# A change to a kernel

A Trainium2 kernel in Tile for eight cores. Each change is traced through the code before it is run; then its result is given, and at the end why.

## The inputs

From the reference program:

~~~python
kernel_name = 'mk_conv_attn_hybrid_d2_conv_nchw128_340f67'
~~~

The reference program's inputs, by name, type and shape, before any split over the cores:

~~~text
x: bfloat16 [8, 128, 64, 64]
L0_conv_W_in: bfloat16 [128, 512]
L0_conv_conv_w: bfloat16 [256, 2]
L0_conv_conv_b: bfloat16 [256]
L0_conv_W_x: bfloat16 [256, 40]
L0_conv_W_dt: bfloat16 [8, 256]
L0_conv_b_dt: bfloat16 [256]
L0_conv_A_log: bfloat16 [256, 16]
L0_conv_D: bfloat16 [256]
L0_conv_W_out: bfloat16 [256, 128]
L0_conv_gn_gamma: bfloat16 [128]
L0_conv_gn_beta: bfloat16 [128]
L1_attn_W1: bfloat16 [256, 16]
L1_attn_b1: bfloat16 [16]
L1_attn_w2: bfloat16 [16, 1]
L1_attn_b2: bfloat16 [1]
L1_ffn_gate_w: bfloat16 [64, 128]
L1_ffn_gate_b: bfloat16 [64]
L1_ffn_weight1: bfloat16 [64, 129, 512]
L1_ffn_weight2: bfloat16 [64, 513, 128]
~~~

## The kernel

This version passes the check below. Parts that the changes do not touch are left out, as marked.

~~~python
import numpy as np
import concourse.bass as bass
import concourse.tile as tile
from concourse import mybir
from concourse.kernels.custom_comms.mesh import (
    tile_mesh_allgather_device,
    tile_mesh_alltoall_device,
)
BF = mybir.dt.bfloat16
F32 = mybir.dt.float32
ALU = mybir.AluOpType
AF = mybir.ActivationFunctionType
GROUPS8 = [list(range(8))]
L = 4096
LN2_50 = 34.657359027997264
# ... lines 16 to 22 left out
def _tables():
    ident = np.eye(128, dtype=np.float32)
    upper = np.triu(np.ones((128, 128), np.float32), 1)
    grp = np.kron(np.eye(4), np.ones((32, 32))).astype(np.float32) / (32.0 * L)
# ... lines 27 to 31 left out
    return ident, upper, grp, signs
class _Act:
# ... lines 34 to 38 left out
    def _after(self, ins, first):
        info = mybir.DependencyInfo(mybir.DependencyClass.NoSync, mybir.DependencyReason.DATA)
        self.tc.add_manual_dep(ins.ins, first.ins.name, info, reason="act table order")
    def activation(self, *args, **kw):
        i = self.sc.activation(*args, **kw)
        if self.load is not None:
            self._after(i, self.load)
        self.since.append(i)
        return i
    def table(self, name):
        load = self.sc.preload_act_table_set(name)
        for i in self.since:
            self._after(load, i)
        if self.load is not None and not self.since:
            self._after(load, self.load)
        self.load, self.since = load, []
def kernel(tc: tile.TileContext, ins: dict, outs: list) -> None:
    nc = tc.nc
    V, G, T = nc.vector, nc.gpsimd, nc.tensor
    S = _Act(tc)
    out = outs[0]
    ident_np, upper_np, grp_np, signs_np = _tables()
    ident_d = nc.inline_tensor(ident_np, name="ident_tab")
    upper_d = nc.inline_tensor(upper_np, name="upper_tab")
    grp_d = nc.inline_tensor(grp_np, name="grp_tab")
    signs_d = nc.inline_tensor(signs_np, name="signs_tab")
    bc_dram = nc.dram_tensor("bc_scratch", [32, 2, 2048], BF)
    with tc.tile_pool(name="outer", bufs=1) as op:
        xt = op.tile([128, L + 2], BF, name="xt")
        o_sb = op.tile([128, L], F32, name="o_sb")
        ident = op.tile([128, 128], F32, name="ident")
        identb = op.tile([128, 128], BF, name="identb")
        upper = op.tile([128, 128], BF, name="upper")
        grp = op.tile([128, 128], F32, name="grp")
# ... lines 73 to 78 stand in the diff
            nc.sync.dma_start(out=xt[:, 2 + 1024 * i : 2 + 1024 * (i + 1)], in_=xin[:, 1024 * i : 1024 * (i + 1)])
        S.dma_start(out=ident[:], in_=ident_d[:, :])
        S.dma_start(out=grp[:], in_=grp_d[:, :])
        G.dma_start(out=identb[:], in_=ident_d[:, :])
        G.dma_start(out=upper[:], in_=upper_d[:, :])
        V.memset(ones16[:], 1.0)
        def col(ap):
            return ap.rearrange("(p o) -> p o", o=1)
        with (
            tc.tile_pool(name="mam", bufs=1) as mp,
            tc.tile_pool(name="mw", bufs=2) as mw,
            tc.tile_pool(name="mw3", bufs=3) as mw3,
            tc.tile_pool(name="bcp", bufs=5) as bcp,
            tc.tile_pool(name="tmpp", bufs=1) as tmpp,
        ):
# ... lines 94 to 109 left out
            S.dma_start(out=win[:], in_=ins["L0_conv_W_in"][:, :])
            S.dma_start(out=cw[:], in_=ins["L0_conv_conv_w"].rearrange("d k -> (d k)").rearrange("(o f) -> o f", o=1).partition_broadcast(128))
            S.dma_start(out=wx[:], in_=ins["L0_conv_W_x"].rearrange("(h p) n -> p h n", p=128))
            S.dma_start(out=wdt[:], in_=ins["L0_conv_W_dt"][:, :])
            S.dma_start(out=wout[:], in_=ins["L0_conv_W_out"].rearrange("(h p) n -> p h n", p=128))
            S.dma_start(out=alogb[:], in_=ins["L0_conv_A_log"].rearrange("(h p) n -> p h n", p=128))
            for i, k in enumerate(("L0_conv_conv_b", "L0_conv_b_dt", "L0_conv_D")):
                for h in range(2):
                    G.dma_start(out=smallb[:, 2 * i + h : 2 * i + h + 1], in_=col(ins[k][128 * h : 128 * (h + 1)]))
            G.dma_start(out=smallb[:, 6:7], in_=col(ins["L0_conv_gn_gamma"][:]))
            G.dma_start(out=smallb[:, 7:8], in_=col(ins["L0_conv_gn_beta"][:]))
            V.tensor_copy(small[:], smallb[:])
            V.tensor_copy(gam[:], small[:, 6:8])
            bdt30 = mp.tile([128, 2], F32, name="bdt30")
            c30 = mp.tile([128, 1], F32, name="c30")
            V.tensor_scalar(bdt30[:], small[:, 2:4], -1.0, 30.0, op0=ALU.mult, op1=ALU.add)
            V.memset(c30[:], 30.0)
            cwv = cw[:].rearrange("p (d k) -> p d k", k=2)
            V.tensor_tensor(w0[:], win[:, 0:256], cwv[:, :, 0], op=ALU.mult)
            V.tensor_tensor(w1[:], win[:, 0:256], cwv[:, :, 1], op=ALU.mult)
            for h in range(2):
# ... lines 131 to 136 stand in the diff
                    for p in range(2):
                        for h in range(2):
                            ps = pps.tile([128, 1024], F32, name="pj")
                            for q in range(2):
                                ks = slice(1024 * half + 512 * q, 1024 * half + 512 * (q + 1))
                                pv = prv[:, ks, 1] if p == 0 else cur[:, ks, 0]
                                T.matmul(ps[:, 512 * q : 512 * q + 512], w1[:, 128 * h : 128 * h + 128], cur[:, ks, p], start=True, stop=False)
                                T.matmul(ps[:, 512 * q : 512 * q + 512], w0[:, 128 * h : 128 * h + 128], pv, start=False, stop=True)
                            S.activation(xh[:, h, p, 1024 * half : 1024 * half + 1024], ps[:], AF.Silu, bias=small[:, h : h + 1])
                    for p in range(2):
                        ps = pps.tile([128, 1024], F32, name="pj")
                        for q in range(2):
                            ks = slice(1024 * half + 512 * q, 1024 * half + 512 * (q + 1))
                            for h in range(2):
                                T.matmul(ps[0:40, 512 * q : 512 * q + 512], wx[:, h, :], xh[:, h, p, ks], start=(h == 0), stop=(h == 1))
                        V.tensor_copy(xd[:, p, 1024 * half : 1024 * half + 1024], ps[0:40, :])
                    hs = slice(1024 * half, 1024 * half + 1024)
                    nc.sync.dma_start(out=bc_dram[:, :, hs], in_=xd[8:40, :, hs])
                for p in range(2):
                    for h in range(2):
                        for half in range(2):
                            ps = pps.tile([128, 1024], F32, name="pj")
                            for q in range(2):
# ... lines 160 to 165 stand in the diff
            with (
                tc.tile_pool(name="psq", bufs=4, space=bass.MemoryType.PSUM) as psq,
                tc.tile_pool(name="psy", bufs=1, space=bass.MemoryType.PSUM) as psy,
            ):
                ch = {}
                it = {}
                def bcast(ap):
                    return ap.unsqueeze(1).to_broadcast([128, 2, 512])
                def prep_mm(c, h, p):
                    d = ch.setdefault(c, {})
                    ks = slice(512 * c, 512 * c + 512)
# ... lines 177 to 184 left out
                    T.matmul(ps[:], wdt[:, 128 * h : 128 * h + 128], xd[0:8, p, ks], start=True, stop=True)
                    S.activation(d["dt"][:, h, p, :], ps[:], AF.Identity, bias=small[:, 2 + h : 3 + h])
                    S.activation(tmp[:, p, :], ps[:], AF.Relu, scale=-1.0, bias=bdt30[:, h : h + 1])
                def prep_act(c, h):
                    tmp = ch[c]["tmp"]
                    S.activation(tmp[:], tmp[:], AF.Exp, scale=-1.0, bias=c30[:])
                    S.activation(tmp[:], tmp[:], AF.Ln, bias=1.0)
                def prep_dt(c, h):
                    d = ch[c]
                    ks = slice(512 * c, 512 * c + 512)
                    V.tensor_tensor(d["dt"][:, h, :, :], d["dt"][:, h, :, :], d["tmp"][:], op=ALU.max)
                    G.tensor_tensor(d["u"][:, h, :, :], d["dt"][:, h, :, :], xh[:, h, :, ks], op=ALU.mult)
                    G.tensor_tensor(d["dts"][:, h, :], d["dt"][:, h, 0, :], d["dt"][:, h, 1, :], op=ALU.add)
                def prep_cb1(c):
                    d = ch[c]
                    ks = slice(512 * c, 512 * c + 512)
# ... lines 201 to 204 left out
                    G.tensor_tensor(cbp[:], bc16[:, 0, :], bc16[:, 1, :], op=ALU.mult)
                def prep_cb2(c):
                    d = ch[c]
                    ps = psq.tile([128, 512], F32, name="q")
                    T.matmul(ps[:], ones16[:], d["cbp"][:], start=True, stop=True)
                    d["wcb"] = wcb = mw.tile([128, 2, 512], BF, name="wcb")
                    for h in range(2):
                        V.tensor_tensor(wcb[:, h, :], ps[:], d["u"][:, h, 0, :], op=ALU.mult)
# ... lines 213 to 225 left out
                def load(i):
                    c, n = divmod(i, 16)
                    ks = slice(512 * c, 512 * c + 512)
                    d = it[i] = {}
                    d["bc"] = bc = bcp.tile([128, 2, 2, 512], BF, name="bc")
                    for z in range(2):
                        nc.sync.dma_start(out=bc[:, z, :, :], in_=bc_dram[16 * z + n : 16 * z + n + 1, :, ks].partition_broadcast(128))
                def exps(i):
# ... lines 234 to 237 left out
                    for h in range(2):
                        S.activation(d["a"][:, h, :, :], k["dt"][:, h, :, :], AF.Exp, scale=aneg[:, h, n : n + 1])
                        S.activation(d["P"][:, h, :], k["dts"][:, h, :], AF.Exp, scale=aneg[:, h, n : n + 1])
                def b_even(i):
                    d, k = it[i], ch[i // 16]
                    d["be"] = mw3.tile([128, 2, 512], BF, name="be")
                    V.tensor_tensor(d["be"][:], k["u"][:, :, 0, :], bcast(d["bc"][:, 0, 0, :]), op=ALU.mult)
                def b_odd(i):
                    d, k = it[i], ch[i // 16]
                    d["bo"] = mw3.tile([128, 2, 512], BF, name="bo")
                    G.tensor_tensor(d["bo"][:], k["u"][:, :, 1, :], bcast(d["bc"][:, 0, 1, :]), op=ALU.mult)
# ... lines 249 to 279 left out
                def ge_op(i):
                    d = it[i]
                    d["ge"] = mw.tile([128, 2, 512], BF, name="ge")
                    V.tensor_tensor(d["ge"][:], d["ca"][:], d["H"][:, :, 0:512], op=ALU.mult)
                def go_op(i):
                    d = it[i]
                    d["go"] = mw.tile([128, 2, 512], BF, name="go")
                    G.tensor_tensor(d["go"][:], d["H"][:, :, 1:513], bcast(d["bc"][:, 1, 1, :]), op=ALU.mult)
                def y_mm(i):
                    c, n = divmod(i, 16)
                    ks = slice(512 * c, 512 * c + 512)
                    d, k = it[i], ch[c]
                    if n == 0:
                        k["ye"] = psy.tile([128, 2, 512], F32, name="ye")
                        k["yo"] = psy.tile([128, 2, 512], F32, name="yo")
                        for h in range(2):
                            T.matmul(k["ye"][:, h, :], diagd[:, h, :], xh[:, h, 0, ks], start=True, stop=False)
                            T.matmul(k["ye"][:, h, :], identb[:], k["wcb"][:, h, :], start=False, stop=False)
                            T.matmul(k["yo"][:, h, :], diagd[:, h, :], xh[:, h, 1, ks], start=True, stop=False)
                    for h in range(2):
                        T.matmul(k["ye"][:, h, :], identb[:], d["ge"][:, h, :], start=False, stop=(n == 15))
                    for h in range(2):
                        T.matmul(k["yo"][:, h, :], identb[:], d["go"][:, h, :], start=False, stop=(n == 15))
                    del it[i]
                def gate(c):
                    k = ch[c]
                    ks = slice(512 * c, 512 * c + 512)
                    k["yg"] = mw.tile([128, 2, 2, 512], BF, name="yg")
                    V.tensor_tensor(k["yg"][:, :, 0, :], k["ye"][:], sz[:, :, 0, ks], op=ALU.mult)
                    V.tensor_tensor(k["yg"][:, :, 1, :], k["yo"][:], sz[:, :, 1, ks], op=ALU.mult)
                def proj(c, p):
                    k = ch[c]
                    ps = psq.tile([128, 512], F32, name="q")
                    for h in range(2):
                        T.matmul(ps[:], wout[:, h, :], k["yg"][:, h, p, :], start=(h == 0), stop=(h == 1))
                    ov = o_sb[:, 1024 * c : 1024 * c + 1024].rearrange("c (k p) -> c p k", p=2)
                    j = 2 * c + p
                    S.activation(ov[:, p, :], ps[:], AF.Identity, accum_out=gstat[:, 0, j : j + 1])
                    sq = mw.tile([128, 512], BF, name="sq")
                    S.activation(sq[:], ps[:], AF.Square, accum_out=gstat[:, 1, j : j + 1])
# ... lines 320 to 323 left out
                E = mybir.EngineType
                with tc.manual_schedule(engines={E.PE, E.DVE, E.Pool, E.Activation}):
# ... lines 326 to 334 left out
                    for i in range(64):
# ... lines 336 to 356 left out
                        if i + 2 < 64:
                            b_even(i + 2)
                        if i > 0:
                            y_mm(i - 1)
                        if n == 2 and c > 0:
                            proj(c - 1, 0)
                        if n == 3 and c > 0:
                            proj(c - 1, 1)
                        if 4 <= n <= 13 and pieces:
                            pieces.pop(0)()
                    y_mm(63)
# ... lines 368 to 387 stand in the diff
                tc.tile_pool(name="aps1", bufs=1, space=bass.MemoryType.PSUM) as nps,
# ... lines 389 to 456 stand in the diff
                        V.bn_aggr(mv[:, k, 0:2], st6[:, k, :])
                    V.tensor_scalar(mv[:, :, 2], mv[:, :, 1], 1e-5, None, op0=ALU.add)
                def rstd(mv):
# ... lines 460 to 467 stand in the diff
                    V.tensor_copy(ttok[:, 4 * c : 4 * c + 4, :], ps[:])
                def f_stat(c):
                    d = fe[c]
                    d["mv"] = aw.tile([128, 4, 4], F32, name="mv")
                    stats(ttok[:, 4 * c : 4 * c + 4, :], d["mv"])
                def f_rstd(c):
                    rstd(fe[c]["mv"])
                def f_xln(c):
                    mv = fe[c]["mv"]
# ... lines 477 to 517 stand in the diff
                    for k in range(4):
# ... lines 519 to 676 stand in the diff
                first = True
                for e in range(8):
                    for hc in range(4):
                        hs = slice(128 * hc, 128 * hc + 128)
                        T.matmul(ph[:, e, hc, :], fw1[:, e, hs], pool_r[:, :, e], start=first, stop=False, skip_group_check=True)
# ... lines 682 to 688 stand in the diff
                for e in range(8):
                    for hc in range(4):
                        T.matmul(po[:, :, e], fw2[:, e, hc, :], hT[:, e, hc, :], start=first, stop=False, skip_group_check=True)
                        first = False
                    T.matmul(po[:, :, e], fw2b[:, e, :], ones[:], start=False, stop=True, skip_group_check=True)
                o_s = fp.tile([128, 8, 8], BF, name="o_s")
                o_r = fp.tile([128, 8, 8], BF, name="o_r")
                V.tensor_copy(o_s[:], po[:])
                tile_mesh_alltoall_device(tc, o_r[:], o_s[:], replica_groups=GROUPS8)
                psb = fps.tile([64, 128], BF, name="pt")
                T.transpose(psb[:], o_r[:].rearrange("p a b -> p (a b)"), identb[:])
                oe = fp.tile([64, 128], BF, name="oe")
                V.tensor_copy(oe[:], psb[:])
                fin = fp.tile([128, L], BF, name="fin")
                every = fp.tile([128, 8, L], BF, name="every")
                for c in range(8):
                    cs = slice(512 * c, 512 * c + 512)
                    ps = fps.tile([128, 512], F32, name="pf")
                    T.matmul(ps[:], oe[:], psel[:, cs], start=True, stop=True)
                    V.tensor_tensor(fin[:, cs], ps[:], o_sb[:, cs], op=ALU.add)
                tile_mesh_allgather_device(tc, every[:], fin[:], "R p f -> S p R f", replica_groups=GROUPS8)
# ... lines 710 to 712 left out
~~~

## The check

Each version is built for the chip and then run in the instruction-level simulator with its race detector on. The run must end, and the outputs must be finite and agree with the reference within bounds. A version can fail by a data race, a semaphore race, a deadlock, NaN or inf, wrong values, a read of memory that it has not written, or a refusal by the build. The simulator fills memory that was never written with NaN and refuses most reads of bytes that still belong to an earlier tile. Tile gives a tile its slot at its first write; tiles of one tag take their slots in the order in which the code first writes them, while other ready work may be reordered; a deadlock over slots is found when the kernel is built. The race detector takes semaphore waits and drains, with what follows from them, as order. Queue order serves between TensorE's matmuls and transposes, except in the row-tile case below; on another engine it does not order a compute instruction's write after an earlier compute instruction's read, whatever the distance. It also counts as data races, when nothing orders them, two engines on one PSUM bank and 32-partition quadrant, reads included; two matmuls from different row tiles of one tiling mode into one bank and quadrant; and two Pool instructions in which different Q7 cores both read or both write the same 16 partitions, the cores being counted from each operand's start partition. A wait on an engine's compute instruction covers its earlier compute instructions. Most reads of SBUF or PSUM bytes last written under another tensor's name are refused, padding included.

## Change 1, to the kernel above

~~~diff
--- before.py
+++ after.py
@@ -73,6 +73,18 @@
         ones16 = op.tile([16, 128], BF, name="ones16")
         gam = op.tile([128, 2], F32, name="gam")
         gstat = op.tile([128, 2, 8], F32, name="gstat")
+        w1t = op.tile([128, 2, 16], BF, name="w1t")
+        w2b = op.tile([16, 1], BF, name="w2b")
+        b1b = op.tile([16, 1], BF, name="b1b")
+        b1f = op.tile([16, 1], F32, name="b1f")
+        b2b = op.tile([128, 1], BF, name="b2b")
+        b2f = op.tile([128, 1], F32, name="b2f")
+        gbb = op.tile([64, 1], BF, name="gbb")
+        gb = op.tile([64, 1], F32, name="gb")
+        gwb = op.tile([64, 128], BF, name="gwb")
+        gwt = op.tile([128, 64], BF, name="gwt")
+        sgn = op.tile([16, 512], BF, name="sgn")
+        coef = op.tile([128, 4], F32, name="coef")
         xin = ins["x"].rearrange("b c h w -> (b c) (h w)")
         V.memset(xt[:, 0:2], 0.0)
         for i in range(4):
@@ -131,6 +143,13 @@
                 V.tensor_scalar(diagd[:, h, :], identb[:], small[:, 4 + h : 5 + h], None, op0=ALU.mult)
             cur = xt[:, 2 : 2 + L].rearrange("c (k p) -> c k p", p=2)
             prv = xt[:, 0:L].rearrange("c (k p) -> c k p", p=2)
+            G.dma_start(out=sgn[:], in_=signs_d[:, :])
+            nc.sync.dma_start(out=w1t[:], in_=ins["L1_attn_W1"].rearrange("(z p) a -> p z a", p=128))
+            nc.sync.dma_start(out=w2b[:], in_=ins["L1_attn_w2"][:, :])
+            nc.sync.dma_start(out=b1b[:], in_=col(ins["L1_attn_b1"][:]))
+            nc.sync.dma_start(out=b2b[:], in_=col(ins["L1_attn_b2"][:]).partition_broadcast(128))
+            nc.sync.dma_start(out=gwb[:], in_=ins["L1_ffn_gate_w"][:, :])
+            nc.sync.dma_start(out=gbb[:], in_=col(ins["L1_ffn_gate_b"][:]))
             S.table("silu_and_others")
             with tc.tile_pool(name="pps", bufs=4, space=bass.MemoryType.PSUM) as pps:
                 for half in range(2):
@@ -160,6 +179,16 @@
                                 ks = slice(1024 * half + 512 * q, 1024 * half + 512 * (q + 1))
                                 T.matmul(ps[:, 512 * q : 512 * q + 512], win[:, 256 + 128 * h : 384 + 128 * h], cur[:, ks, p], start=True, stop=True)
                             S.activation(sz[:, h, p, 1024 * half : 1024 * half + 1024], ps[:], AF.Silu)
+                V.tensor_copy(b1f[:], b1b[:])
+                V.tensor_copy(b2f[:], b2b[:])
+                V.tensor_copy(gb[:], gbb[:])
+                ps = pps.tile([128, 1024], F32, name="pj")
+                for i in range(4):
+                    T.matmul(ps[:, i : i + 1], sgn[:, 128 * i : 128 * i + 128], w2b[:], start=(i == 0), stop=(i == 3), skip_group_check=True)
+                V.tensor_copy(coef[:], ps[:, 0:4])
+                psb = pps.tile([128, 2048], BF, name="pj")
+                T.transpose(psb[:, 0:64], gwb[:], identb[0:64, 0:64])
+                V.tensor_copy(gwt[:], psb[:, 0:64])
             S.table("natural_log_exp_and_others")
             S.activation(aneg[:], alogb[:], AF.Exp)
             V.tensor_scalar(aneg[:], aneg[:], -1.0, None, op0=ALU.mult)
@@ -368,20 +397,19 @@
                     gate(3)
                     proj(3, 0)
                     proj(3, 1)
-        with (
-            tc.tile_pool(name="att", bufs=1) as ap,
-            tc.tile_pool(name="tailp", bufs=1) as tp,
-        ):
+        with tc.tile_pool(name="tailp", bufs=1) as tp:
             lg = tp.tile([64, L], F32, name="lg")
+            cand = tp.tile([64, 64], F32, name="cand")
+            ncm = tp.tile([64, 8], F32, name="ncm")
+            csum = tp.tile([64, 8], F32, name="csum")
             xln2 = tp.tile([128, 32, 128], BF, name="xln2")
-            gwt = tp.tile([128, 64], F32, name="gwt")
-            gb = tp.tile([64, 1], F32, name="gb")
             fw1 = tp.tile([128, 8, 512], BF, name="fw1")
             fw1b = tp.tile([1, 8, 512], BF, name="fw1b")
             fw2 = tp.tile([128, 8, 4, 128], BF, name="fw2")
             fw2b = tp.tile([1, 8, 128], BF, name="fw2b")
             with (
                 tc.tile_pool(name="attb", bufs=1) as bp,
+                tc.tile_pool(name="aw1", bufs=1) as aw1,
                 tc.tile_pool(name="aw", bufs=2) as aw,
                 tc.tile_pool(name="aw3", bufs=3) as aw3,
                 tc.tile_pool(name="aps", bufs=3, space=bass.MemoryType.PSUM) as dps,
@@ -389,68 +417,43 @@
             ):
                 gs = bp.tile([128, 2], F32, name="gs")
                 gsc = bp.tile([128, 8], F32, name="gsc")
-                w1t = bp.tile([128, 2, 16], BF, name="w1t")
-                w2b = bp.tile([16, 1], BF, name="w2b")
-                b1b = bp.tile([16, 1], BF, name="b1b")
-                b1f = bp.tile([16, 1], F32, name="b1f")
-                b2b = bp.tile([128, 1], BF, name="b2b")
-                b2f = bp.tile([128, 1], F32, name="b2f")
-                gbb = bp.tile([64, 1], BF, name="gbb")
-                gwb = bp.tile([64, 128], BF, name="gwb")
-                sgn = bp.tile([16, 512], BF, name="sgn")
-                coef = bp.tile([128, 4], F32, name="coef")
                 Vt = bp.tile([128, 4, L], BF, name="Vt")
                 xln = bp.tile([128, 32, 130], BF, name="xln")
                 ttok = bp.tile([128, 32, 128], F32, name="ttok")
-                G.dma_start(out=sgn[:], in_=signs_d[:, :])
-                nc.sync.dma_start(out=w1t[:], in_=ins["L1_attn_W1"].rearrange("(z p) a -> p z a", p=128))
-                nc.sync.dma_start(out=w2b[:], in_=ins["L1_attn_w2"][:, :])
-                nc.sync.dma_start(out=b1b[:], in_=col(ins["L1_attn_b1"][:]))
-                nc.sync.dma_start(out=b2b[:], in_=col(ins["L1_attn_b2"][:]).partition_broadcast(128))
-                nc.sync.dma_start(out=gwb[:], in_=ins["L1_ffn_gate_w"][:, :])
-                nc.sync.dma_start(out=gbb[:], in_=col(ins["L1_ffn_gate_b"][:]))
                 nc.sync.dma_start(out=fw1[:], in_=ins["L1_ffn_weight1"][:, 0:128, :].rearrange("e d h -> d e h"))
                 nc.sync.dma_start(out=fw1b[:], in_=ins["L1_ffn_weight1"][:, 128:129, :].rearrange("e o h -> o e h"))
                 for e in range(8):
                     nc.sync.dma_start(out=fw2[:, e, :, :], in_=ins["L1_ffn_weight2"][e, 0:512, :].rearrange("(c p) o -> p c o", p=128))
                 nc.sync.dma_start(out=fw2b[:], in_=ins["L1_ffn_weight2"][:, 512:513, :].rearrange("e z o -> z e o"))
-                V.tensor_copy(b1f[:], b1b[:])
-                V.tensor_copy(b2f[:], b2b[:])
-                V.tensor_copy(gb[:], gbb[:])
                 G.memset(xln[:, :, 128:129], 1.0)
-                ps = nps.tile([128, 2, 512], F32, name="av")
-                for i in range(4):
-                    T.matmul(ps[:, 0, i : i + 1], sgn[:, 128 * i : 128 * i + 128], w2b[:], start=(i == 0), stop=(i == 3), skip_group_check=True)
-                V.tensor_copy(coef[:], ps[:, 0, 0:4])
-                psb = nps.tile([128, 512], BF, name="x")
-                T.transpose(psb[:, 0:64], gwb[:], identb[0:64, 0:64])
-                V.tensor_copy(gwt[:], psb[:, 0:64])
-                S.table("natural_log_exp_and_others")
                 V.tensor_reduce(gs[:], gstat[:, :, 0:8], axis=mybir.AxisListType.X, op=ALU.add)
-                ps = nps.tile([128, 2, 512], F32, name="av")
-                T.matmul(ps[:, 0, 0:2], grp[:], gs[:], start=True, stop=True)
-                V.tensor_copy(gsc[:, 0:2], ps[:, 0, 0:2])
+                ps = nps.tile([128, 512], F32, name="x")
+                T.matmul(ps[:, 0:2], grp[:], gs[:], start=True, stop=True)
+                V.tensor_copy(gsc[:, 0:2], ps[:, 0:2])
                 V.tensor_tensor(gsc[:, 2:3], gsc[:, 0:1], gsc[:, 0:1], op=ALU.mult)
                 V.tensor_tensor(gsc[:, 3:4], gsc[:, 1:2], gsc[:, 2:3], op=ALU.subtract)
                 V.tensor_scalar(gsc[:, 3:4], gsc[:, 3:4], 1e-5, None, op0=ALU.add)
                 S.activation(gsc[:, 4:5], gsc[:, 3:4], AF.Ln)
                 S.activation(gsc[:, 4:5], gsc[:, 4:5], AF.Exp, scale=-0.5)
+                S.table("silu_and_others")
                 V.tensor_tensor(gsc[:, 5:6], gsc[:, 4:5], gam[:, 0:1], op=ALU.mult)
                 V.tensor_tensor(gsc[:, 6:7], gsc[:, 0:1], gsc[:, 5:6], op=ALU.mult)
                 V.tensor_tensor(gsc[:, 7:8], gam[:, 1:2], gsc[:, 6:7], op=ALU.subtract)
-                S.table("silu_and_others")
-                for i in range(4):
-                    cs = slice(1024 * i, 1024 * i + 1024)
+                for i in range(8):
+                    cs = slice(512 * i, 512 * i + 512)
                     S.activation(o_sb[:, cs], o_sb[:, cs], AF.Silu, scale=gsc[:, 5:6], bias=gsc[:, 7:8])
                 for i in range(8):
                     cs = slice(512 * i, 512 * i + 512)
-                    (G if i % 2 else V).tensor_tensor(o_sb[:, cs], o_sb[:, cs], xt[:, 2 + 512 * i : 514 + 512 * i], op=ALU.add)
+                    (V if i < 2 else G).tensor_tensor(o_sb[:, cs], o_sb[:, cs], xt[:, 2 + 512 * i : 514 + 512 * i], op=ALU.add)
                 S.table("natural_log_exp_and_others")
-                lnb = bp.tile([128, 1], F32, name="lnb")
-                V.memset(lnb[:], -LN2_50)
                 fe, tl, un = {}, {}, {}
+                early = [True]
+                def scratch(shape, dt):
+                    if early[0]:
+                        return dps.tile(shape, dt, name="d")
+                    return nps.tile(shape, dt, name="x")
                 def stats(src, mv):
-                    st6 = aw.tile([128, 4, 6], F32, name="st6")
+                    st6 = aw1.tile([128, 4, 6], F32, name="st6")
                     for k in range(4):
                         V.bn_stats(st6[:, k, :], src[:, k, :])
                     for k in range(4):
@@ -460,8 +463,8 @@
                     S.activation(mv[:, :, 2], mv[:, :, 2], AF.Ln)
                     S.activation(mv[:, :, 2], mv[:, :, 2], AF.Exp, scale=-0.5)
                 def f_tok(c):
-                    d = fe[c] = {}
-                    ps = nps.tile([128, 4, 128], F32, name="x")
+                    fe[c] = {}
+                    ps = scratch([128, 4, 128], F32)
                     for k in range(4):
                         t0 = 512 * c + 128 * k
                         T.transpose(ps[:, k, :], o_sb[:, t0 : t0 + 128], ident[:])
@@ -477,41 +480,43 @@
                     for k in range(4):
                         V.tensor_scalar(xln[:, 4 * c + k, 0:128], ttok[:, 4 * c + k, :], mv[:, k, 0:1], mv[:, k, 2:3], op0=ALU.subtract, op1=ALU.mult)
                 def f_tr(c):
-                    psb = nps.tile([128, 512], BF, name="x")
+                    psb = scratch([128, 512], BF)
                     for k in range(4):
                         T.transpose(psb[:, 128 * k : 128 * k + 128], xln[:, 4 * c + k, 0:128], identb[:])
                     fe[c]["xlt"] = aw.tile([128, 512], BF, name="xlt")
                     V.tensor_copy(fe[c]["xlt"][:], psb[:])
                 def f_fg(c, z):
                     d = fe[c]
-                    ps = nps.tile([128, 512], F32, name="x")
+                    ps = scratch([128, 512], F32)
                     T.matmul(ps[0:16, :], w1t[:, z, :], d["xlt"][:], start=True, stop=True)
                     if z == 0:
-                        d["fg"] = aw.tile([16, 2, 512], BF, name="fg")
-                        V.tensor_scalar(d["fg"][:, 0, :], ps[0:16, :], b1f[:], None, op0=ALU.add)
-                        d["U"] = aw.tile([128, 4, 512], BF, name="U")
-                        d["UN"] = aw.tile([128, 4, 512], BF, name="UN")
+                        d["f"] = aw.tile([16, 512], BF, name="f")
+                        V.tensor_scalar(d["f"][:], ps[0:16, :], b1f[:], None, op0=ALU.add)
+                        d["U"] = aw3.tile([128, 4, 512], BF, name="U")
+                        d["UN"] = aw3.tile([128, 4, 512], BF, name="UN")
                     else:
-                        V.tensor_copy(d["fg"][:, 1, :], ps[0:16, :])
+                        d["g"] = aw.tile([16, 512], BF, name="g")
+                        V.tensor_copy(d["g"][:], ps[0:16, :])
                 def f_uv(c, z, i):
                     d = fe[c]
-                    ps = nps.tile([128, 512], F32, name="x")
-                    T.matmul(ps[:], sgn[:, 128 * i : 128 * i + 128], d["fg"][:, z, :], start=True, stop=True)
+                    ps = scratch([128, 512], F32)
+                    T.matmul(ps[:], sgn[:, 128 * i : 128 * i + 128], (d["g"] if z else d["f"])[:], start=True, stop=True)
                     if z == 0:
                         S.activation(d["U"][:, i, :], ps[:], AF.Exp)
                         V.tensor_scalar(d["UN"][:, i, :], d["U"][:, i, :], coef[:, i : i + 1], None, op0=ALU.mult)
                     else:
                         S.activation(Vt[:, i, 512 * c : 512 * c + 512], ps[:], AF.Exp)
                 def feat_pieces(c):
-                    fs = [lambda: f_tok(c), lambda: f_stat(c), lambda: f_rstd(c), lambda: f_xln(c), lambda: f_tr(c), lambda: f_fg(c, 0), lambda: f_fg(c, 1)]
-                    for z in range(2):
+                    fs = [lambda: f_tok(c), lambda: f_stat(c), lambda: f_rstd(c), lambda: f_xln(c), lambda: f_tr(c)]
+                    for z in (1, 0):
+                        fs.append(lambda z=z: f_fg(c, z))
                         for i in range(4):
                             fs.append(lambda z=z, i=i: f_uv(c, z, i))
                     return fs
                 def t_t2(c):
                     d = tl[c] = {}
                     av = un[c]["av"]
-                    rec = aw.tile([128, 4], F32, name="rec")
+                    rec = aw1.tile([128, 4], F32, name="rec")
                     V.tensor_scalar(rec[:], av[:, :, 128], 1e-10, None, op0=ALU.add)
                     V.reciprocal(rec[:], rec[:])
                     d["t2"] = t2 = aw.tile([128, 4, 128], F32, name="t2")
@@ -519,158 +524,213 @@
                         V.scalar_tensor_tensor(t2[:, k, :], av[:, k, 0:128], rec[:, k : k + 1], ttok[:, 4 * c + k, :], op0=ALU.mult, op1=ALU.add)
                 def t_stat(c):
                     d = tl[c]
-                    d["mv"] = aw.tile([128, 4, 4], F32, name="mv2")
+                    d["mv"] = aw1.tile([128, 4, 4], F32, name="mv2")
                     stats(d["t2"][:], d["mv"])
                 def t_rstd(c):
                     rstd(tl[c]["mv"])
                 def t_xf(c):
                     d = tl[c]
                     mv = d["mv"]
-                    d["xf"] = xf = aw.tile([128, 4, 128], F32, name="xf")
+                    xf = aw1.tile([128, 4, 128], F32, name="xf")
                     for k in range(4):
                         V.tensor_scalar(xf[:, k, :], d["t2"][:, k, :], mv[:, k, 0:1], mv[:, k, 2:3], op0=ALU.subtract, op1=ALU.mult)
-                    G.tensor_copy(xln2[:, 4 * c : 4 * c + 4, :], xf[:])
+                    hi = xln2[:, 4 * c : 4 * c + 4, :]
+                    d["lo"] = lo_ = aw1.tile([128, 4, 128], BF, name="lo")
+                    G.tensor_copy(hi, xf[:])
+                    G.tensor_tensor(lo_[:], xf[:], hi, op=ALU.subtract)
                 def t_tr(c):
                     d = tl[c]
-                    ps = nps.tile([128, 4, 128], F32, name="x")
-                    for k in range(4):
-                        T.transpose(ps[:, k, :], d["xf"][:, k, :], ident[:])
-                    d["xft"] = aw.tile([128, 512], F32, name="xft")
-                    V.tensor_copy(d["xft"][:], ps[:].rearrange("p a b -> p (a b)"))
+                    ps = scratch([128, 2, 4, 128], BF)
+                    for k in range(4):
+                        T.transpose(ps[:, 0, k, :], xln2[:, 4 * c + k, :], identb[:])
+                    for k in range(4):
+                        T.transpose(ps[:, 1, k, :], d["lo"][:, k, :], identb[:])
+                    d["xt"] = aw1.tile([128, 2, 512], BF, name="xt2")
+                    V.tensor_copy(d["xt"][:], ps[:].rearrange("p z a b -> p z (a b)"))
                 def t_lg(c):
-                    ps = nps.tile([128, 512], F32, name="x")
-                    T.matmul(ps[0:64, :], gwt[:], tl[c]["xft"][:], start=True, stop=True)
-                    V.tensor_scalar(lg[:, 512 * c : 512 * c + 512], ps[0:64, :], gb[:], None, op0=ALU.add)
+                    d = tl[c]
+                    cs = slice(512 * c, 512 * c + 512)
+                    ps = scratch([128, 512], F32)
+                    for z in range(2):
+                        T.matmul(ps[0:64, :], gwt[:], d["xt"][:, z, :], start=(z == 0), stop=(z == 1))
+                    V.tensor_scalar(lg[:, cs], ps[0:64, :], gb[:], None, op0=ALU.add)
+                    V.max(cand[:, 8 * c : 8 * c + 8], lg[:, cs])
+                    V.tensor_scalar(ncm[:, c : c + 1], cand[:, 8 * c : 8 * c + 1], -1.0, None, op0=ALU.mult)
+                def t_ex(c):
+                    cs = slice(512 * c, 512 * c + 512)
+                    junk = aw1.tile([64, 512], BF, name="junk")
+                    S.activation(junk[:], lg[:, cs], AF.Exp, bias=ncm[:, c : c + 1], accum_out=csum[:, c : c + 1])
                 def t_t2t(c):
                     d = tl[c]
-                    ps = nps.tile([128, 4, 128], F32, name="x")
+                    ps = scratch([128, 4, 128], F32)
                     for k in range(4):
                         T.transpose(ps[:, k, :], d["t2"][:, k, :], ident[:])
                     V.tensor_copy(o_sb[:, 512 * c : 512 * c + 512], ps[:].rearrange("p a b -> p (a b)"))
                 def tail_pieces(c):
-                    return [lambda f=f: f(c) for f in (t_stat, t_rstd, t_xf, t_tr, t_lg, t_t2t)]
-                units = [(c, jb) for c in range(8) for jb in range(4 * c + 4)]
-                def lo(u):
-                    c, jb = units[u]
-                    return 128 * max(0, jb - 4 * c)
-                def sc_d(u):
-                    c, jb = units[u]
-                    i0, js, U = lo(u), slice(128 * jb, 128 * jb + 128), fe[c]["U"]
-                    w = un[u, 0] = {}
-                    w["d"] = []
-                    for g in range(2):
-                        d = dps.tile([128, 512], F32, name="d")
-                        w["d"].append(d)
-                        for hf in range(2):
-                            i = 2 * g + hf
-                            T.matmul(d[:, i0:512], Vt[:, i, js], U[:, i, i0:512], start=(hf == 0), stop=(hf == 1))
-                def sc_n(u):
-                    c, jb = units[u]
-                    i0, js, UN = lo(u), slice(128 * jb, 128 * jb + 128), fe[c]["UN"]
-                    w = un[u, 0]
-                    w["n"] = []
+                    return [lambda f=f: f(c) for f in (t_stat, t_rstd, t_xf, t_t2t, t_tr, t_lg, t_ex)]
+                pairs = [(c, j) for c in range(8) for j in range(2 * c + 2)]
+                npair = len(pairs)
+                def lo(k):
+                    c, j = pairs[k]
+                    return 128 * max(0, 2 * j - 4 * c)
+                def prod(dst, k, y, g, key):
+                    c, j = pairs[k]
+                    i0, jb, U = lo(k), 2 * j + y, fe[c][key]
+                    for hf in range(2):
+                        i = 2 * g + hf
+                        T.matmul(dst[:, i0:512], Vt[:, i, 128 * jb : 128 * jb + 128], U[:, i, i0:512], start=(hf == 0), stop=(hf == 1))
+                def sc_d(k, yg):
+                    w = un.setdefault((k, 0), {"d": [], "n": []})
+                    d = dps.tile([128, 512], F32, name="d")
+                    w["d"].append(d)
+                    prod(d, k, yg // 2, yg % 2, "U")
+                def sc_n(k, y):
+                    w = un[k, 0]
                     for g in range(2):
                         d = nps.tile([128, 512], F32, name=f"n{g}")
                         w["n"].append(d)
-                        for hf in range(2):
-                            i = 2 * g + hf
-                            T.matmul(d[:, i0:512], Vt[:, i, js], UN[:, i, i0:512], start=(hf == 0), stop=(hf == 1))
-                def act_r(u):
-                    w, i0 = un[u, 0], lo(u)
-                    lnd = aw.tile([128, 2, 512], F32, name="lnd")
+                        prod(d, k, y, g, "UN")
+                def act_r(k):
+                    w, i0 = un[k, 0], lo(k)
+                    lnd = aw1.tile([128, 4, 512], F32, name="lnd")
+                    for yg in range(4):
+                        S.activation(lnd[:, yg, i0:512], w["d"][yg][:, i0:512], AF.Ln, scale=float(2.0**-50))
+                    w["R"] = aw.tile([128, 4, 512], BF, name="R")
+                    S.activation(w["R"][:, :, i0:512], lnd[:, :, i0:512], AF.Exp, scale=-1.0)
+                    w["T"] = aw.tile([128, 4, 512], BF, name="Tt")
+                def dve_t(k, y):
+                    w, i0 = un[k, 0], lo(k)
                     for g in range(2):
-                        S.activation(lnd[:, g, i0:512], w["d"][g][:, i0:512], AF.Ln, scale=float(2.0**-50))
-                    w["R"] = aw3.tile([128, 2, 512], BF, name="R")
-                    S.activation(w["R"][:, :, i0:512], lnd[:, :, i0:512], AF.Exp, scale=-1.0, bias=lnb[:, 0:1])
-                def dve_t(u):
-                    w, i0 = un[u, 0], lo(u)
-                    Tt = aw3.tile([128, 2, 512], BF, name="Tt")
-                    for g in range(2):
-                        V.tensor_tensor(Tt[:, g, i0:512], w["n"][g][:, i0:512], w["R"][:, g, i0:512], op=ALU.mult)
-                    w["s"] = aw3.tile([128, 512], BF, name="s")
-                    G.tensor_tensor(w["s"][:, i0:512], Tt[:, 0, i0:512], Tt[:, 1, i0:512], op=ALU.add)
-                def act_e(u):
-                    c, jb = units[u]
-                    w, i0 = un[u, 0], lo(u)
-                    w["e"] = e = aw3.tile([128, 512], BF, name="e")
-                    S.activation(e[:, i0:512], w["s"][:, i0:512], AF.Exp, bias=b2f[:])
-                    if jb >= 4 * c:
-                        G.tensor_tensor(e[:, i0 : i0 + 128], e[:, i0 : i0 + 128], upper[:], op=ALU.mult)
-                def av_mm(u):
-                    c, jb = units[u]
-                    if jb == 0:
+                        yg = 2 * y + g
+                        V.tensor_tensor(w["T"][:, yg, i0:512], w["n"][yg][:, i0:512], w["R"][:, yg, i0:512], op=ALU.mult)
+                def pool_s(k):
+                    w, i0 = un[k, 0], lo(k)
+                    w["s"] = aw.tile([128, 2, 512], BF, name="s")
+                    tv = w["T"][:].rearrange("p (y g) n -> p y g n", g=2)
+                    G.tensor_tensor(w["s"][:, :, i0:512], tv[:, :, 0, i0:512], tv[:, :, 1, i0:512], op=ALU.add)
+                def act_e(k):
+                    c, j = pairs[k]
+                    w, i0 = un[k, 0], lo(k)
+                    w["e"] = e = aw3.tile([128, 2, 512], BF, name="e")
+                    S.activation(e[:, :, i0:512], w["s"][:, :, i0:512], AF.Exp, scale=float(2.0**-50), bias=b2f[:])
+                    for y in range(2):
+                        m0 = 128 * (2 * j + y - 4 * c)
+                        if m0 >= 0:
+                            G.tensor_tensor(e[:, y, m0 : m0 + 128], e[:, y, m0 : m0 + 128], upper[:], op=ALU.mult)
+                def av_mm(k):
+                    c, j = pairs[k]
+                    if j == 0:
                         un[c] = {"av": nps.tile([128, 4, 256], F32, name="av")}
-                    av, e = un[c]["av"], un[u, 0]["e"]
-                    for sb in range(max(0, jb - 4 * c), 4):
-                        T.matmul(av[:, sb, 0:129], e[:, 128 * sb : 128 * sb + 128], xln[:, jb, 0:129], start=(jb == 0 and sb % 2 == 0), stop=(jb == 4 * c + sb), skip_group_check=True)
-                    if jb == 4 * c + 3:
+                    av, e = un[c]["av"], un[k, 0]["e"]
+                    for y in range(2):
+                        jb = 2 * j + y
+                        for sb in range(max(0, jb - 4 * c), 4):
+                            T.matmul(av[:, sb, 0:129], e[:, y, 128 * sb : 128 * sb + 128], xln[:, jb, 0:129], start=(jb == 0 and sb % 2 == 0), stop=(jb == 4 * c + sb), skip_group_check=True)
+                    del un[k, 0]
+                    if j == 2 * c + 1:
                         t_t2(c)
-                        todo.extend(tail_pieces(c))
-                todo = []
-                for f in feat_pieces(0):
-                    f()
+                        tails.extend(tail_pieces(c))
+                tails = []
+                feats = {c: feat_pieces(c) for c in range(8)}
                 E = mybir.EngineType
                 with tc.manual_schedule(engines={E.PE, E.DVE, E.Pool, E.Activation}):
-                    nu = len(units)
-                    sc_d(0)
-                    for u in range(nu + 3):
-                        if u < nu:
-                            c, jb = units[u]
-                            if jb == 0 and c < 7:
-                                fts = feat_pieces(c + 1)
-                                left = 4 * c + 3
-                            need = u + 1 < nu and units[u + 1][1] == 0
-                            k = len(fts) if left <= 1 else -(-len(fts) // left)
-                            for _ in range(k):
-                                fts.pop(0)()
-                            left -= 1
-                            if todo:
-                                todo.pop(0)()
-                            if u + 1 < nu:
-                                sc_d(u + 1)
-                            sc_n(u)
-                            act_r(u)
-                            dve_t(u)
-                        elif todo:
-                            todo.pop(0)()
-                        if 0 <= u - 2 < nu:
-                            act_e(u - 2)
-                        if 0 <= u - 3 < nu:
-                            av_mm(u - 3)
-                    while todo:
-                        todo.pop(0)()
+                    f0, f1 = feats.pop(0), feats.pop(1)
+                    for i in range(len(f0) + 3):
+                        if i < len(f0):
+                            f0[i]()
+                        if i >= 3:
+                            f1[i - 3]()
+                    for yg in range(3):
+                        sc_d(0, yg)
+                    sc_d(0, 3)
+                    early[0] = False
+                    for k in range(npair + 2):
+                        live = k < npair
+                        take = []
+                        if live:
+                            c, j = pairs[k]
+                            nf = feats.get(c + 1, [])
+                            steps = 2 * c + 2 - j - 1
+                            need = len(nf) if steps <= 0 else -(-len(nf) // steps)
+                            for _ in range(need):
+                                take.append(nf.pop(0))
+                            while len(take) < 2 and tails:
+                                take.append(tails.pop(0))
+                            nf2 = feats.get(c + 2, []) if j >= 3 else []
+                            while len(take) < 2 and nf:
+                                take.append(nf.pop(0))
+                            while len(take) < 2 and nf2:
+                                take.append(nf2.pop(0))
+                        else:
+                            take, tails[:] = tails[:], []
+                        half = len(take) // 2 if len(take) > 2 else 1
+                        if live:
+                            act_r(k)
+                            sc_n(k, 0)
+                            if k + 1 < npair and pairs[k + 1][1] != 0:
+                                sc_d(k + 1, 0)
+                                sc_d(k + 1, 1)
+                            dve_t(k, 0)
+                        for f in take[:half]:
+                            f()
+                        if live and k + 1 < npair:
+                            if pairs[k + 1][1] == 0:
+                                for f in take[half:]:
+                                    f()
+                                take = []
+                                sc_d(k + 1, 0)
+                                sc_d(k + 1, 1)
+                            sc_d(k + 1, 2)
+                        if 0 <= k - 1 < npair:
+                            act_e(k - 1)
+                        for f in take[half:]:
+                            f()
+                        if k >= 2:
+                            av_mm(k - 2)
+                        if live:
+                            sc_n(k, 1)
+                            if k + 1 < npair:
+                                sc_d(k + 1, 3)
+                            dve_t(k, 1)
+                            pool_s(k)
+                    early[0] = True
+                    while tails:
+                        tails.pop(0)()
             with (
                 tc.tile_pool(name="ffn", bufs=1) as fp,
+                tc.tile_pool(name="ffw", bufs=2) as fw,
                 tc.tile_pool(name="fps", bufs=2, space=bass.MemoryType.PSUM) as fps,
             ):
                 top = fp.tile([64, 8], F32, name="top")
-                nmax = fp.tile([64, 1], F32, name="nmax")
-                ssum = fp.tile([64, 1], F32, name="ssum")
-                E = fp.tile([64, L], F32, name="E")
-                E2 = fp.tile([64, L], F32, name="E2")
+                gm = fp.tile([64, 4], F32, name="gm")
+                sc8 = fp.tile([64, 8], F32, name="sc8")
                 psel = fp.tile([64, L], BF, name="psel")
                 pselT = fp.tile([128, 32, 64], BF, name="pselT")
-                V.max(top[:], lg[:])
-                V.tensor_scalar(nmax[:], top[:, 0:1], -1.0, None, op0=ALU.mult)
-                S.activation(E[:], lg[:], AF.Exp, bias=nmax[:], accum_out=ssum[:])
-                S.activation(top[:], top[:], AF.Exp, bias=nmax[:])
-                V.match_replace(E2[:], top[:], E[:], 0.0)
-                V.tensor_tensor(E[:], E[:], E2[:], op=ALU.subtract)
-                V.reciprocal(ssum[:], ssum[:])
-                V.tensor_scalar(psel[:], E[:], ssum[:], None, op0=ALU.mult)
-                for g in range(4):
-                    psb = fps.tile([128, 8, 64], BF, name="pt")
-                    for k in range(8):
-                        b = 8 * g + k
+                V.max(top[:], cand[:])
+                V.tensor_scalar(gm[:, 0:1], top[:, 0:1], -1.0, None, op0=ALU.mult)
+                S.activation(sc8[:], ncm[:], AF.Exp, scale=-1.0, bias=gm[:, 0:1])
+                V.tensor_tensor(sc8[:], sc8[:], csum[:], op=ALU.mult)
+                V.tensor_reduce(gm[:, 1:2], sc8[:], axis=mybir.AxisListType.X, op=ALU.add)
+                S.activation(gm[:, 2:3], gm[:, 1:2], AF.Ln)
+                V.tensor_tensor(gm[:, 3:4], gm[:, 0:1], gm[:, 2:3], op=ALU.subtract)
+                pp = fps.tile([128, 64], F32, name="pp")
+                for c in range(8):
+                    cs = slice(512 * c, 512 * c + 512)
+                    pc = fw.tile([64, 512], BF, name="pc")
+                    S.activation(pc[:], lg[:, cs], AF.Exp, bias=gm[:, 3:4])
+                    V.scalar_tensor_tensor(psel[:, cs], lg[:, cs], top[:, 7:8], pc[:], op0=ALU.is_ge, op1=ALU.mult)
+                    psb = fps.tile([128, 4, 64], BF, name="pt")
+                    for k in range(4):
+                        b = 4 * c + k
                         T.transpose(psb[:, k, :], psel[:, 128 * b : 128 * b + 128], identb[0:64, 0:64])
-                    V.tensor_copy(pselT[:, 8 * g : 8 * g + 8, :], psb[:])
-                pp = fps.tile([128, 64], F32, name="pp")
-                for b in range(32):
-                    T.matmul(pp[:], xln2[:, b, :], pselT[:, b, :], start=(b == 0), stop=(b == 31))
-                pool_s = fp.tile([128, 8, 8], BF, name="pool_s")
+                    V.tensor_copy(pselT[:, 4 * c : 4 * c + 4, :], psb[:])
+                    for b in range(4 * c, 4 * c + 4):
+                        T.matmul(pp[:], xln2[:, b, :], pselT[:, b, :], start=(b == 0), stop=(b == 31))
+                S.table("gelu_and_others")
+                pool_s_ = fp.tile([128, 8, 8], BF, name="pool_s")
                 pool_r = fp.tile([128, 8, 8], BF, name="pool_r")
-                V.tensor_copy(pool_s[:].rearrange("p a b -> p (a b)"), pp[:])
-                tile_mesh_alltoall_device(tc, pool_r[:], pool_s[:], replica_groups=GROUPS8)
+                V.tensor_copy(pool_s_[:].rearrange("p a b -> p (a b)"), pp[:])
+                tile_mesh_alltoall_device(tc, pool_r[:], pool_s_[:], replica_groups=GROUPS8)
                 ones = fp.tile([1, 8], BF, name="ones")
                 V.memset(ones[:], 1.0)
                 ph = fps.tile([128, 8, 4, 8], F32, name="pp")
@@ -682,7 +742,6 @@
                         first = False
                         T.matmul(ph[:, e, hc, :], fw1b[:, e, hs], ones[:], start=False, stop=True, skip_group_check=True)
                 hT = fp.tile([128, 8, 4, 8], BF, name="hT")
-                S.table("gelu_and_others")
                 S.activation(hT[:], ph[:], AF.Gelu)
                 po = fps.tile([128, 8, 8], F32, name="pp")
                 first = True
~~~

### Trace

1. The diff, hunk by hunk.
 - Outer pool: twelve constants move in (`w1t` to `coef`); `gwt` becomes BF.
 - Mamba start: seven constant loads are issued earlier.
 - After `sz`: `coef` and `gwt` are computed in `pps` slots of tag `pj`.
 - Tail pools: `att` goes, `aw1` (bufs=1) comes; `cand`, `ncm`, `csum` are new.
 - Head of the attention: the statistic goes to tag `x`; Silu runs in 8 pieces; the residual add is split 2 on V and 6 on G.
 - Features: `scratch` picks tag `d` or `x`; `U` and `UN` go to `aw3`; `f` and `g` are split.
 - Tails: bf16 hi/lo logits, per-chunk max and exp sums.
 - Scores: key blocks are paired; tags `lnd`, `R`, `Tt`, `s`, `e` double in size.
 - The schedule loop is new.
 - FFN: top-8 comes from `cand`, and `psel` is made with `is_ge`.

2. Constants. Each new `V.tensor_copy` (`b1f`, `b2f`, `gb`) reads a tile that a DMA wrote in full. `coef` takes four matmul columns in one bank, `start` only at i=0; the other columns find their bits clear and overwrite. The Trainium skill's PSUM page gives exactly this idiom for groups with disjoint columns. The `psb` tile [128, 2048] BF is 4096 bytes, as is `pj` F32, so the tag keeps its size. `gwt` is all 128 partitions by 64 columns, written by the copy of the transpose. Closed.

3. PSUM banks in the attention: `d` 3, `x` 1, `n0` 1, `n1` 1, `av` [128,4,256] F32 2. That is 8 of 8. `t_tr` needs [128,2,4,128] BF, 2048 bytes, one bank. Closed.

4. Does the fourth `d` tile block? `sc_d(0, 3)` is issued before `act_r(0)` with three slots. PE waits for the release of `d[0]`, which the first Ln of `act_r(0)` gives; that Ln needs only `d[0]`. In a middle trip, `d(k+1,0)`, `d(k+1,1)` and `d(k+1,2)` need the Lns of `d(k,1)`, `d(k,2)` and `d(k,3)`, all in `act_r(k)`, earlier in the code. `d(k+1,3)` needs the first Ln of `act_r(k+1)`, and nothing ahead of that Ln on ScalarE waits for later PE work. No cycle.

5. Pair indices. At c=0, j=0: jb 0 and 1, lo=0, masks at m0=0 and 128. The y=1 block is computed from column 0, but `av_mm` starts at sb=1. At c=7, j=15: jb 30 and 31, lo=256, m0=256 and 384. `Vt` for block c+1 is written before the pairs of c+1, because `need` empties `nf` at the last steps. The scale 2^-50 moves from `lnb` into the exp of `s`: Ln takes d·2^-50, so R is 2^50/d, and `act_e` multiplies back. The values agree.

6. SBUF in the attention scope, since many tiles grow. Bytes per partition, padded to 32:
 - outer: `xt` 8224, `o_sb` 16384, `ident` and `grp` 1024, `identb` and `upper` 512, `ones16` 256, `gam` 32, `gstat` 64, `w1t` 64, seven small columns 224, `gwb` 256, `gwt` 128, `sgn` 1024, `coef` 32: 28224.
 - `tailp`: `lg` 16384, `cand` 256, `ncm` and `csum` 64, `xln2` 8192, `fw1` 8192, `fw1b` 8192, `fw2` 8192, `fw2b` 2048: 51520.
 - `attb`: `gs` and `gsc` 64, `Vt` 32768, `xln` 8320, `ttok` 16384: 57536.
 - `aw1`: `st6` 96, `rec` 32, `mv2` 64, `xf` 2048, `lo` 1024, `xt2` 2048, `junk` 1024, `lnd` 8192: 14528.
 - `aw`, two slots of 64 + 1024·3 + 2048 (`t2`) + 4096·2 (`R`, `Tt`) + 2048 (`s`) = 15424: 30848.
 - `aw3`, three slots of 4096·2 + 2048 = 10240: 30720.
 The sum is 213376.

7. What is the limit? The Trainium skill's SBUF page gives 224 KiB active less 16 KiB of DMA descriptor scratch, about 208 KiB, or 212992 bytes. The sum exceeds it by 384 bytes. Is that only padding? Taking away all padding (28 for `xt`, 24 for `gam`, 204 for the seven columns, 16 `coef`, 24 `gs`, 16 `rec`: 312) leaves 213064, still 72 over. All six pools are open together: `outer` encloses the kernel, `tailp` the attention, and the inner pools share one `with`. The page's "about" leaves the finding a narrow one. By these numbers the space does not suffice.

8. The other slot chains. `R`, `Tt` and `s` have two slots, released by `dve_t(k, 1)`, `pool_s(k)` and `act_e(k)`, all before the writes for k+2. `e` has three slots; `av_mm(k-2)` runs after `act_e(k-1)`. `U` of c+2 replaces that of c-1, whose products are finished. These close.

9. Does `t2`, two slots, close? A block has 5+2·5=15 feature pieces, and in a live trip tails are taken only where `len(take) < 2`.
 - c=1 (k=2..5): feature pieces 5,5,5,0. Tails of 0 enter at k=3; two go at k=5.
 - c=2 (k=6..11): 3,3,3,3,3,0. `t_t2(1)` comes at k=7; at k=11 `t_xf(0)` and `t_t2t(0)` go, which frees `t2(0)`.
 - c=3 (k=12..19): 3, then six times 2, then 0. `t_t2(2)` at k=13 takes the freed slot; at k=19 `t_tr(0)` and `t_lg(0)` go.
 - c=4: k=20 takes 2 feature pieces, k=21 takes ceil(13/8)=2. No tail is taken.
 At k=21 `av_mm(19)` calls `t_t2(3)`. The two slots hold `t2(1)` and `t2(2)`. The readers of `t2(1)` (`t_stat(1)`, `t_xf(1)`, `t_t2t(1)`) are still in `tails`, behind `t_ex(0)`. Their DVE instructions come after the write that waits for the slot, and the block is under `tc.manual_schedule` with DVE among its engines. If that keeps the written order on DVE, this is a cycle over slots.

10. The FFN. The exp sums are rescaled by exp(gm − ncm), with `gm` the negated global max and `scale=-1.0`, giving exp(cm − max). `top[:, 7:8]` is the eighth largest, since each chunk keeps its own eight largest. The PSUM tags `pp`, `pt` and `pf` at two slots take 6 banks: [128,8,4,8] F32 is 1024 bytes. `pp` lives through the loop while `pt` rotates. Closed.

11. Weighing. Two faults stand, both met while the kernel is built. The space total is over 208 KiB with or without padding; a pool that does not fit needs no schedule to be found. The `t2` cycle needs the scheduler to reach k=21 and to keep the DVE order. The space refusal is ranked first; the slot deadlock is the strong alternative, should the usable space be a little larger than 212992 bytes. The forecast is a refusal by the build for lack of space.

Verdict before the run: the build refuses it (chance of passing: 5 in 100).

### Result

The version was refused by the build.

~~~text
ValueError: Not enough space for pool "aw3" with 30 kb per partition, max_allocated=0 in MemoryType.SB. There was 29.46875 kb per partition left
Pool allocated at kernel.py:464
~~~

## Trying a fix

Steps 6 and 7 found this fault: `aw3` asks for 30 kb (30720 bytes) and 29.46875 kb (30176) is left, 544 short. A repair must free that; writing `t2` over `ttok` frees 4096 and also removes step 9's slot cycle.

~~~diff
--- before.py
+++ after.py
@@ -520,5 +520,5 @@
                     V.tensor_scalar(rec[:], av[:, :, 128], 1e-10, None, op0=ALU.add)
                     V.reciprocal(rec[:], rec[:])
-                    d["t2"] = t2 = aw.tile([128, 4, 128], F32, name="t2")
+                    d["t2"] = t2 = ttok[:, 4 * c : 4 * c + 4, :]
                     for k in range(4):
                         V.scalar_tensor_tensor(t2[:, k, :], av[:, k, 0:128], rec[:, k : k + 1], ttok[:, 4 * c + k, :], op0=ALU.mult, op1=ALU.add)
@@ -526,5 +526,5 @@
                     d = tl[c]
                     d["mv"] = aw1.tile([128, 4, 4], F32, name="mv2")
-                    stats(d["t2"][:], d["mv"])
+                    stats(d["t2"], d["mv"])
                 def t_rstd(c):
                     rstd(tl[c]["mv"])
~~~

The pool `aw` shrinks by two slots of 2048 bytes, so `aw3` fits with 3552 bytes to spare. Block c of `ttok` is last needed by `t_t2(c)` itself, which reads and writes the same elements in one instruction; the tails then read the sum there. No `t2` slot remains to wait for. The risk is a fault that the space refusal hid in the new schedule, or a tolerance missed by the bf16 hi/lo logits. Chance of passing: 77 in 100.

The patched version passed the check.

The run confirms that the space suffices and that no fault hidden by the refusal fails the check; nothing ran on a chip. The patch cures the fault and keeps the pairing, the slot counts of every tag but `t2` and the new schedule. It gives up only the values of `ttok` block c from before the sum, which no printed line reads later. That the `t2` cycle would have locked is not proven, since no run had the space without it.

## Why change 1 failed

The rule is the allocator's: a pool must fit in what the pools already open leave of a partition, and the SBUF page puts the usable space at about 208 KiB. Before the change `aw3` held `R`, `Tt`, `s` and `e` at half their present width, 3 · 6144 = 18432 bytes, and `U` and `UN` had two slots in `aw`. Giving those two a third slot and doubling the width of the others, even with `R`, `Tt` and `s` cut from three slots to two, took more than the room that was left. `lnd` is not to blame: its one slot takes the 8192 bytes that its two slots took before.

On a chip. The build refuses this version, so no program exists and nothing reaches a chip.

The trace in hindsight. The forecast of the trace was right, and by the right cause. Steps 6 and 7 decided it: they count an excess of 384 bytes, where the message gives 544. The 160 bytes between them are unexplained; the printed lines do not show them. The doubt in step 7 about the page's "about 208 KiB" is settled: the space does not suffice.

The counts of step 9 stand on a recount. The features of block 1 were popped before the loop, so the trips k=0 and k=1 take `feats.get(1, [])`, which is empty. No piece of block 2 went early, since `j >= 3` first holds at k=5, so k=2 to 5 take its fifteen as 5, 5, 5, 0.

The cycle over `t2` in step 9 was not run. The patched version has no `t2` slots, so its pass neither confirms nor refutes that cycle.

To carry over. When a change adds a pool, gives tags more slots and widens tiles, add up in bytes every pool open at the same time, slots times size, against about 208 KiB per partition.
